# A change to a kernel

A Trainium2 kernel in Tile for eight cores. Each change is traced through the code before it is run; then its result is given, and at the end why.

## The inputs

From the reference program:

~~~python
kernel_name = 'mk_adaln_d1_jaxref_r8_d4ba2e'
~~~

The reference program's inputs, by name, type and shape, before any split over the cores:

~~~text
L0_attn_hidden_states: bfloat16 [4, 512, 256]
L0_attn_W_in: bfloat16 [3080, 256]
L0_attn_conv_w: bfloat16 [2560, 4]
L0_attn_conv_b: bfloat16 [2560]
L0_attn_A: bfloat16 [8]
L0_attn_D: bfloat16 [8]
L0_attn_dt_bias: bfloat16 [8]
L0_attn_norm_weight: bfloat16 [512]
L0_attn_W_out: bfloat16 [256, 512]
L0_ffn_factors: bfloat16 [8, 256, 256]
L0_ffn_bias: bfloat16 [256]
L0_c: bfloat16 [4, 256]
L0_wmod: bfloat16 [256, 1536]
~~~

## The kernel

This version passes the check below. Lines that stand in the diff are not repeated here, as marked.

~~~python
import numpy as np
import ml_dtypes
import concourse.bass as bass
import concourse.tile as tile
from concourse import mybir
from concourse.libnrt import PhysicalAddress, get_fabric, logical_to_physical_core_id
BF = mybir.dt.bfloat16
# ... lines 8 to 14 stand in the diff
    ab = ("core_a", "core_b")
    return {
        "L0_attn_hidden_states": (ab, None, None),
        "L0_c": (ab, None),
        "L0_attn_A": ("hbm",),
        "L0_attn_D": ("hbm",),
        "L0_attn_dt_bias": ("hbm",),
        "L0_attn_norm_weight": ("hbm",),
        "L0_attn_W_out": (None, "hbm"),
# ... lines 24 to 38 stand in the diff
    x_d = ins["L0_attn_hidden_states"]
    win = ins["L0_attn_W_in"]
    cw_d, cb_d = ins["L0_attn_conv_w"], ins["L0_attn_conv_b"]
# ... lines 42 to 411 stand in the diff
                    cc.remote_dma(gath[:, tau, r, :], fin[:, tau, :], remote_sem=cc.sems[2 + tau], pid=dst.pnc, routing_id=dst.rid, dma_engine_mask=mask)
                    if r == 0:
                        n = 0
                        for q in range(8):
# ... lines 416 to 423 stand in the diff
~~~

## The check

Each version is built for the chip and then run in the instruction-level simulator with its race detector on. The run must end, and the outputs must be finite and agree with the reference within bounds. A version can fail by a data race, a semaphore race, a deadlock, NaN or inf, wrong values, a read of memory that it has not written, or a refusal by the build. The simulator fills memory that was never written with NaN and refuses most reads of bytes that still belong to an earlier tile. Tile gives a tile its slot at its first write; tiles of one tag take their slots in the order in which the code first writes them, while other ready work may be reordered; a deadlock over slots is found when the kernel is built. The race detector takes semaphore waits and drains, with what follows from them, as order. Queue order serves between TensorE's matmuls and transposes, except in the row-tile case below; on another engine it does not order a compute instruction's write after an earlier compute instruction's read, whatever the distance. It also counts as data races, when nothing orders them, two engines on one PSUM bank and 32-partition quadrant, reads included; two matmuls from different row tiles of one tiling mode into one bank and quadrant; and two Pool instructions in which different Q7 cores both read or both write the same 16 partitions, the cores being counted from each operand's start partition. A wait on an engine's compute instruction covers its earlier compute instructions. Most reads of SBUF or PSUM bytes last written under another tensor's name are refused, padding included.

## Change 1, to the kernel above

~~~diff
--- before.py
+++ after.py
@@ -8,7 +8,7 @@
 F32 = mybir.dt.float32
 ACT = mybir.ActivationFunctionType
 ALU = mybir.AluOpType
-AX = mybir.AxisListType
+ENG = mybir.EngineType
 P = 128
 EPS = 1e-5
 def input_shard_spec():
@@ -24,15 +24,17 @@
     }
 def _mask(a, b):
     return get_fabric().get_dma_mask(a.rid, int(a.se_id), b.rid, int(b.se_id))
-def _core_table():
-    t = np.zeros((2, P, 3 * P), np.float32)
-    for h in range(2):
-        for j in range(P):
-            t[h, (h * 64 + j) % P, j] = 1.0
-        for j in range(64):
-            t[h, h * 64 + j, P + j] = 1.0
-            t[h, h * 64 + j, 2 * P + 64 + j] = 1.0
-    return t.reshape(2 * P, 3 * P).astype(ml_dtypes.bfloat16)
+def _consts():
+    i = np.arange(P)
+    t = np.zeros((P, 5 * P + 2), np.float32)
+    t[:, 0:P] = np.eye(P)
+    t[:, P : 2 * P] = i[:, None] <= i[None, :]
+    t[:, 2 * P : 3 * P] = i[:, None] > i[None, :]
+    t[:, 3 * P : 4 * P] = np.where(i[None, :] < i[:, None], -1e30, 0.0)
+    t[:, 4 * P : 5 * P] = 1.0
+    t[:64, 5 * P] = 1.0 / 64
+    t[64:, 5 * P + 1] = 1.0 / 64
+    return t.astype(ml_dtypes.bfloat16)
 def kernel(tc: tile.TileContext, ins: dict, outs: list) -> None:
     nc = tc.nc
     V, S, G, T = nc.vector, nc.scalar, nc.gpsimd, nc.tensor
@@ -42,370 +44,423 @@
     wmod = ins["L0_wmod"]
     fac = ins["L0_ffn_factors"]
     out = outs[0]
-    table = nc.inline_tensor(_core_table(), name="core_table")
+    table = nc.inline_tensor(_consts(), name="const_table")
     with (
         tc.sbuf_pool(name="sb", bufs=1) as sb,
-        tc.psum_pool(name="ps", bufs=8) as psp,
+        tc.psum_pool(name="ps", bufs=1) as psp,
         nc.allow_non_contiguous_dma(reason="small parameter loads"),
         nc.allow_low_precision(reason="bf16 operands"),
+        tc.manual_schedule(engines={ENG.PE, ENG.Activation, ENG.DVE}),
     ):
         def st(shape, dt, name):
             return sb.tile(shape, dt, name=name)
-        def ps(name, dt=F32):
-            return psp.tile([P, 512 if dt == F32 else 1024], dt, name=name, tag="ps")
+        BUFS = {"pp": 2, "cp": 3, "m": 2, "y": 1}
+        def ps(tag, name, dt=F32):
+            return psp.tile([P, 512 if dt == F32 else 1024], dt, name=name, tag=tag, bufs=BUFS[tag])
+        def mm(o, lhsT, rhs, start, stop):
+            T.matmul(o, lhsT=lhsT, rhs=rhs, start=start, stop=stop, skip_group_check=True)
+        early = tc.manual_schedule(engines={ENG.Pool, ENG.SP})
+        early.__enter__()
+        S.preload_act_table_set("natural_log_exp_and_others")
         x_sb = st([P, 4, 256], BF, "x_sb")
         xv = x_d[0].rearrange("(c p) d -> p c d", p=P)
         nc.sync.dma_start(out=x_sb[:, 0:2, :], in_=xv[:, 0:2, :])
         nc.scalar.dma_start(out=x_sb[:, 2:4, :], in_=xv[:, 2:4, :])
         c_sb = st([P, 2], BF, "c_sb")
         nc.gpsimd.dma_start(out=c_sb[:], in_=ins["L0_c"][0].rearrange("(k p) -> p k", p=P))
+        tab = st([P, 5 * P + 2], BF, "tab")
+        nc.scalar.dma_start(out=tab[:], in_=table[:, :])
+        ident, upper, lower = tab[:, 0:P], tab[:, P : 2 * P], tab[:, 2 * P : 3 * P]
+        neg, ones, blk = tab[:, 3 * P : 4 * P], tab[:, 4 * P : 5 * P], tab[:, 5 * P : 5 * P + 2]
         wm = st([P, 2, 1536], BF, "wm")
         wmv = wmod.rearrange("(k p) e -> p k e", p=P)
         nc.scalar.dma_start(out=wm[:, :, 0:512], in_=wmv[:, :, 0:512])
-        pid = nc.sync.partition_id()
-        hh = pid % 2
+        hs = nc.sync.partition_id() % 2
         w_sb = st([P, 12, 256], BF, "w_sb")
         wdt_sb = st([4, 256], BF, "wdt_sb")
-        nc.sync.dma_start(out=wdt_sb[:], in_=win[bass.ds(hh * 4 + 3072, 4), :])
-        nc.sync.dma_start(
-            out=w_sb[:, 0:2, :],
-            in_=win[bass.ds(hh * 256 + 512, 256), :].rearrange("(t p) d -> p t d", p=P),
-        )
-        nc.sync.dma_start(
-            out=w_sb[:, 2:6, :],
-            in_=win[bass.ds(hh * 512 + 1024, 512), :].rearrange("(t p) d -> p t d", p=P),
-        )
-        cw = st([P, 10, 4], BF, "cw")
-        cbias_b = st([P, 10], BF, "cbias_b")
-        for t0, n, base, step in ((0, 2, 0, 256), (2, 4, 512, 512), (6, 4, 1536, 512)):
+        nc.sync.dma_start(out=wdt_sb[:], in_=win[bass.ds(hs * 4 + 3072, 4), :])
+        for t0, n, base, step in ((0, 2, 512, 256), (2, 4, 1024, 512), (6, 4, 2048, 512), (10, 2, 0, 256)):
             nc.sync.dma_start(
-                out=cw[:, t0 : t0 + n, :],
-                in_=cw_d[bass.ds(hh * step + base, n * P), :].rearrange("(t p) k -> p t k", p=P),
+                out=w_sb[:, t0 : t0 + n, :],
+                in_=win[bass.ds(hs * step + base, n * P), :].rearrange("(t p) d -> p t d", p=P),
             )
-            nc.sync.dma_start(
-                out=cbias_b[:, t0 : t0 + n],
-                in_=cb_d[bass.ds(hh * step + base, n * P)].rearrange("(t p) -> p t", p=P),
-            )
-        nc.sync.dma_start(
-            out=w_sb[:, 6:10, :],
-            in_=win[bass.ds(hh * 512 + 2048, 512), :].rearrange("(t p) d -> p t d", p=P),
-        )
-        nc.sync.dma_start(
-            out=w_sb[:, 10:12, :],
-            in_=win[bass.ds(hh * 256, 256), :].rearrange("(t p) d -> p t d", p=P),
-        )
-        tab = st([P, 3 * P], BF, "tab")
-        nc.sync.dma_start(out=tab[:], in_=table[bass.ds(hh * P, P), :])
-        ab = st([P, 8], BF, "ab")
-        nc.gpsimd.dma_start(out=ab[:, 0:4], in_=ins["L0_attn_dt_bias"][:].partition_broadcast(P))
-        nc.gpsimd.dma_start(out=ab[:, 4:8], in_=ins["L0_attn_A"][:].partition_broadcast(P))
-        dcol_b = st([P, 2], BF, "dcol_b")
-        for h2 in range(2):
-            nc.gpsimd.dma_start(
-                out=dcol_b[h2 * 64 : h2 * 64 + 64, :],
-                in_=ins["L0_attn_D"].rearrange("(r h) -> h r", h=2)[h2].partition_broadcast(64),
-            )
-        nw_b = st([P, 2], BF, "nw_b")
-        nc.gpsimd.dma_start(out=nw_b[:], in_=ins["L0_attn_norm_weight"].rearrange("(k p) -> p k", p=P))
         wout_sb = st([P, 2, 256], BF, "wout_sb")
-        nc.scalar.dma_start(out=wout_sb[:], in_=ins["L0_attn_W_out"].rearrange("(k p) e -> p k e", p=P))
-        nc.scalar.dma_start(out=wm[:, :, 512:1536], in_=wmv[:, :, 512:1536])
-        fb = st([1, 256], BF, "fb")
-        nc.gpsimd.dma_start(out=fb[:], in_=ins["L0_ffn_bias"].rearrange("(o d) -> o d", o=1))
+        nc.sync.dma_start(out=wout_sb[:], in_=ins["L0_attn_W_out"].rearrange("(k p) e -> p k e", p=P))
+        nc.sync.dma_start(out=wm[:, :, 512:1536], in_=wmv[:, :, 512:1536])
         fac_sb = st([P, 8, 2, 256], BF, "fac_sb")
         facv = fac.rearrange("r (k p) e -> p r k e", p=P)
-        nc.scalar.dma_start(out=fac_sb[:, 0:4], in_=facv[:, 0:4])
-        nc.scalar.dma_start(out=fac_sb[:, 4:8], in_=facv[:, 4:8])
-        ident = st([P, P], BF, "ident")
-        ones = st([P, P], BF, "ones")
-        upper = st([P, P], BF, "upper")
-        lower = st([P, P], BF, "lower")
-        neg = st([P, 4, P], BF, "neg")
-        V.memset(ones[:], 1.0)
-        G.affine_select(out=ident[:], in_=ones[:], compare_op=ALU.is_equal, fill=0.0, base=0, pattern=[[-1, P]], channel_multiplier=1)
-        G.affine_select(out=upper[:], in_=ones[:], compare_op=ALU.is_ge, fill=0.0, base=0, pattern=[[1, P]], channel_multiplier=-1)
-        G.affine_select(out=lower[:], in_=ones[:], compare_op=ALU.is_gt, fill=0.0, base=0, pattern=[[-1, P]], channel_multiplier=1)
-        V.memset(neg[:], 0.0)
-        G.affine_select(out=neg[:], in_=neg[:], compare_op=ALU.is_ge, fill=-30000.0, base=0, pattern=[[0, 4], [1, P]], channel_multiplier=-1)
+        xo_sb = st([P, 2, 256], BF, "xo_sb")
+        nc.sync.dma_start(out=xo_sb[:], in_=x_d[0][bass.ds(hs * 256, 256), :].rearrange("(t p) d -> p t d", p=P))
+        for q in range(2):
+            nc.sync.dma_start(out=fac_sb[:, 4 * q : 4 * q + 4], in_=facv[:, 4 * q : 4 * q + 4])
+        pre = st([P, 10, 515], BF, "pre")
+        epsb = st([P, 1], F32, "epsb")
+        G.memset(epsb[:], EPS)
+        ab = st([P, 12], BF, "ab")
+        G.dma_start(out=ab[:, 0:4], in_=ins["L0_attn_dt_bias"][:].partition_broadcast(P))
+        G.dma_start(out=ab[:, 4:8], in_=ins["L0_attn_A"][:].partition_broadcast(P))
+        hg = nc.gpsimd.partition_id() % 2
+        cwr = st([10, 640], BF, "cwr")
+        cwv = cw_d.rearrange("(r c) k -> r (c k)", c=P)
+        cbv = cb_d.rearrange("(r c) -> r c", c=P)
+        for t0, n, base, step in ((0, 2, 0, 2), (2, 4, 4, 4), (6, 4, 12, 4)):
+            G.dma_start(out=cwr[t0 : t0 + n, 0:512], in_=cwv[bass.ds(hg * step + base, n), :])
+            G.dma_start(out=cwr[t0 : t0 + n, 512:640], in_=cbv[bass.ds(hg * step + base, n), :])
+        G.memset(pre[:, :, 0:3], 0.0)
+        G.dma_start(out=ab[:, 8:12], in_=ins["L0_attn_D"][:].partition_broadcast(P))
+        nw_b = st([P, 2], BF, "nw_b")
+        G.dma_start(out=nw_b[:], in_=ins["L0_attn_norm_weight"].rearrange("(k p) -> p k", p=P))
+        fb = st([1, 256], BF, "fb")
+        G.dma_start(out=fb[:], in_=ins["L0_ffn_bias"].rearrange("(o d) -> o d", o=1))
         mhalf = st([P, 16], F32, "mhalf")
-        V.memset(mhalf[:], -0.5)
+        G.memset(mhalf[:], -0.5)
+        def rsqrt(dst, src, name):
+            lg = st([P, src.shape[-1]], F32, name + "_lg")
+            S.activation(lg[:], src, ACT.Ln, bias=epsb[:, 0:1])
+            S.activation(dst, lg[:], ACT.Exp, scale=-0.5)
+        mv = st([P, 4, 2], F32, "ln1_mv")
+        rs1 = st([P, 4], F32, "ln1_rs")
+        st6 = st([P, 4, 6], F32, "ln1_st")
+        for g in range(2):
+            for c in (2 * g, 2 * g + 1):
+                V.bn_stats(st6[:, c, :], x_sb[:, c, :])
+            for c in (2 * g, 2 * g + 1):
+                V.bn_aggr(mv[:, c, :], st6[:, c, :])
+            rsqrt(rs1[:, 2 * g : 2 * g + 2], mv[:, 2 * g : 2 * g + 2, 1], f"ln1_{g}")
         ce = st([P, 2], F32, "ce")
         S.activation(ce[:], c_sb[:], ACT.Exp, scale=-1.0)
+        sc = st([P, 2], BF, "sc")
         V.tensor_scalar(ce[:], ce[:], 1.0, None, op0=ALU.add)
         V.reciprocal(ce[:], ce[:])
-        sc = st([P, 2], BF, "sc")
         V.tensor_tensor(sc[:], ce[:], c_sb[:], op=ALU.mult)
-        mod_ps = ps("mod_ps")
-        def mod_cols(j0, j1):
-            for j in range(j0, j1):
-                for k in range(2):
-                    T.matmul(mod_ps[:, j : j + 1], lhsT=wm[:, k, j * P : (j + 1) * P], rhs=sc[:, k : k + 1], start=(k == 0), stop=(k == 1))
-        mod_cols(0, 4)
-        ca1 = st([P, 2], F32, "ca1")
-        sa = st([P, 2], F32, "sa")
-        V.tensor_scalar(ca1[:], mod_ps[:, 2:4], 1.0, None, op0=ALU.add)
-        V.tensor_copy(sa[:], mod_ps[:, 0:2])
-        def layernorm(src_aps, n, tagname):
-            stats = st([P, n, 6], F32, tagname + "_st")
-            mv = st([P, n, 2], F32, tagname + "_mv")
-            rs = st([P, n], F32, tagname + "_rs")
-            for i in range(n):
-                V.bn_stats(stats[:, i, :], src_aps[i])
-                V.bn_aggr(mv[:, i, :], stats[:, i, :])
-            G.tensor_scalar(rs[:], mv[:, :, 1], EPS, None, op0=ALU.add)
-            G.tensor_tensor(rs[:], rs[:], mhalf[:, 0:n], op=ALU.pow)
-            return mv, rs
+        mod_ps = ps("m", "mod_ps")
+        for j in range(4):
+            for k in range(2):
+                mm(mod_ps[:, j : j + 1], wm[:, k, j * P : (j + 1) * P], sc[:, k : k + 1], k == 0, k == 1)
+        xn = st([P, 4, 256], BF, "xn")
+        xT = ps("pp", "xT", BF)
+        for c in range(4):
+            V.tensor_scalar(xn[:, c, :], x_sb[:, c, :], mv[:, c, 0:1], rs1[:, c : c + 1], op0=ALU.subtract, op1=ALU.mult)
+            for k in range(2):
+                T.transpose(xT[:, k * 512 + c * P : k * 512 + (c + 1) * P], xn[:, c, k * P : (k + 1) * P], ident)
+        msa = st([P, 4], F32, "msa")
+        V.tensor_copy(msa[:, 0:2], mod_ps[:, 0:2])
+        V.tensor_scalar(msa[:, 2:4], mod_ps[:, 2:4], 1.0, None, op0=ALU.add)
         hT = st([P, 2, 512], BF, "hT")
-        xn = st([P, 4, 256], BF, "xn")
-        for g in range(2):
-            mv, rs = layernorm([x_sb[:, 2 * g + i, :] for i in range(2)], 2, f"ln1_{g}")
-            tp = ps(f"xT{g}", BF)
-            for i in range(2):
-                c = 2 * g + i
-                V.tensor_scalar(xn[:, c, :], x_sb[:, c, :], mv[:, i, 0:1], rs[:, i : i + 1], op0=ALU.subtract, op1=ALU.mult)
-                for k in range(2):
-                    T.transpose(tp[:, k * 256 + i * P : k * 256 + (i + 1) * P], xn[:, c, k * P : (k + 1) * P], ident[:])
-            for k in range(2):
-                V.tensor_scalar(hT[:, k, g * 256 : (g + 1) * 256], tp[:, k * 256 : (k + 1) * 256], ca1[:, k : k + 1], sa[:, k : k + 1], op0=ALU.mult, op1=ALU.add)
+        V.tensor_scalar(hT[:, 0, :], xT[:, 0:512], msa[:, 2:3], msa[:, 0:1], op0=ALU.mult, op1=ALU.add)
+        S.activation(hT[:, 1, :], xT[:, 512:1024], ACT.Identity, bias=msa[:, 1:2], scale=msa[:, 3:4])
         wT = st([P, 2, 12 * P], BF, "wT")
         wdtT = st([P, 2, 4], BF, "wdtT")
-        dps = ps("dps", BF)
+        dps = ps("y", "dps", BF)
         for k in range(2):
             T.transpose(dps[:, k * 4 : k * 4 + 4], wdt_sb[:, k * P : (k + 1) * P], ident[0:4, 0:4])
         V.tensor_copy(wdtT[:], dps[:, 0:8].rearrange("p (k e) -> p k e", k=2))
-        def load_w(t0, n, eng):
-            wp = ps(f"wp{t0}", BF)
+        def load_w(t0, n, eng, tag):
+            wp = ps(tag, f"wp{t0}", BF)
             for k in range(2):
                 for i in range(n):
-                    T.transpose(wp[:, (k * n + i) * P : (k * n + i + 1) * P], w_sb[:, t0 + i, k * P : (k + 1) * P], ident[:])
+                    T.transpose(wp[:, (k * n + i) * P : (k * n + i + 1) * P], w_sb[:, t0 + i, k * P : (k + 1) * P], ident)
             src = wp[:, 0 : 2 * n * P].rearrange("p (k e) -> p k e", k=2)
             dst = wT[:, :, t0 * P : (t0 + n) * P]
-            if eng is S:
-                S.copy(dst, src)
-            else:
-                V.tensor_copy(dst, src)
-        load_w(0, 2, V)
-        load_w(2, 4, S)
-        load_w(6, 4, V)
-        load_w(10, 2, S)
-        dt_ps = ps("dt_ps")
+            (S.copy if eng is S else V.tensor_copy)(dst, src)
+        load_w(0, 2, S, "cp")
+        dt_ps = ps("m", "dt_ps")
         for c in range(4):
             for k in range(2):
-                T.matmul(dt_ps[:, c * 4 : c * 4 + 4], lhsT=hT[:, k, c * P : (c + 1) * P], rhs=wdtT[:, k, :], start=(k == 0), stop=(k == 1))
-        dtr = st([P, 16], F32, "dtr")
-        V.tensor_tensor(dtr[:].rearrange("p (c h) -> p c h", h=4), dt_ps[:, 0:16].rearrange("p (c h) -> p c h", h=4), ab[:, 0:4].unsqueeze(1).broadcast_to([P, 4, 4]), op=ALU.add)
-        dte = st([P, 16], F32, "dte")
+                mm(dt_ps[:, c * 4 : c * 4 + 4], hT[:, k, c * P : (c + 1) * P], wdtT[:, k, :], k == 0, k == 1)
+        load_w(2, 4, S, "cp")
+        dtr = st([P, 4, 4], F32, "dtr")
+        V.tensor_tensor(dtr[:], dt_ps[:, 0:16].rearrange("p (c h) -> p c h", h=4), ab[:, 0:4].unsqueeze(1).broadcast_to([P, 4, 4]), op=ALU.add)
+        dte = st([P, 4, 4], F32, "dte")
         V.scalar_tensor_tensor(dte[:], dtr[:], -1.0, dtr[:], op0=ALU.mult, op1=ALU.min)
         S.activation(dte[:], dte[:], ACT.Exp)
         S.activation(dte[:], dte[:], ACT.Ln, bias=1.0)
-        dt = st([P, 16], F32, "dt")
+        dt = st([P, 4, 4], F32, "dt")
         V.scalar_tensor_tensor(dt[:], dtr[:], 0.0, dte[:], op0=ALU.max, op1=ALU.add)
-        a_f = st([P, 16], F32, "a_f")
-        V.tensor_tensor(a_f[:].rearrange("p (c h) -> p c h", h=4), dt[:].rearrange("p (c h) -> p c h", h=4), ab[:, 4:8].unsqueeze(1).broadcast_to([P, 4, 4]), op=ALU.mult)
-        a_b = st([P, 16], BF, "a_b")
-        V.tensor_copy(a_b[:], a_f[:])
-        cs_ps = ps("cs_ps")
-        T.matmul(cs_ps[:, 0:16], lhsT=upper[:], rhs=a_b[:], start=True, stop=True)
-        T.matmul(cs_ps[:, 16:32], lhsT=lower[:], rhs=a_b[:], start=True, stop=True)
-        T.matmul(cs_ps[:, 32:48], lhsT=ones[:], rhs=a_b[:], start=True, stop=True)
-        E = st([P, 48], F32, "E")
-        S.activation(E[:], cs_ps[:, 0:48], ACT.Exp)
-        R = st([P, 4, 4, P], BF, "R")
-        L = st([P, 4, 4, P], BF, "L")
-        for h in range(4):
+        a_b = st([P, 4, 4], BF, "a_b")
+        an_b = st([P, 4, 4], BF, "an_b")
+        V.tensor_tensor(a_b[:], dt[:], ab[:, 4:8].unsqueeze(1).broadcast_to([P, 4, 4]), op=ALU.mult)
+        V.tensor_scalar(an_b[:], a_b[:], -1.0, None, op0=ALU.mult)
+        cwt = st([P, 4, 10], BF, "cwt")
+        cbias = st([P, 10], F32, "cbias")
+        def conv_cols():
+            cps = ps("y", "cps", BF)
+            for k in range(4):
+                T.transpose(cps[:, k * 10 : (k + 1) * 10], cwr[:, k : 512 : 4], ident[0:10, 0:10])
+            T.transpose(cps[:, 40:50], cwr[:, 512:640], ident[0:10, 0:10])
+            V.tensor_copy(cwt[:], cps[:, 0:40].rearrange("p (k t) -> p k t", k=4))
+            V.tensor_copy(cbias[:], cps[:, 40:50])
+        diag = st([P, 10, 4, P], BF, "diag")
+        def make_diag(t):
+            G.affine_select(
+                out=diag[:, t],
+                in_=cwt[:, :, t : t + 1].broadcast_to([P, 4, P]),
+                compare_op=ALU.is_equal, fill=0.0, base=0, pattern=[[0, 4], [-1, P]], channel_multiplier=1,
+            )
+        def in_proj(t, eng):
+            pp = ps("pp", f"pp{t}")
+            for k in range(2):
+                mm(pp[:], wT[:, k, t * P : (t + 1) * P], hT[:, k, :], k == 0, k == 1)
+            (S.copy if eng is S else V.tensor_copy)(pre[:, t, 3:515], pp[:])
+        xbc = st([P, 10, 512], BF, "xbc")
+        def conv(t):
+            cp = ps("cp", f"cp{t}")
+            for k in range(4):
+                mm(cp[:], diag[:, t, k, :], pre[:, t, k : k + 512], k == 0, k == 3)
+            S.activation(xbc[:, t, :], cp[:], ACT.Silu, bias=cbias[:, t : t + 1])
+        sz = st([P, 2, 512], BF, "sz")
+        def z_proj(r):
+            zp = ps("pp", f"zp{r}")
+            for k in range(2):
+                mm(zp[:], wT[:, k, (10 + r) * P : (11 + r) * P], hT[:, k, :], k == 0, k == 1)
+            S.activation(sz[:, r, :], zp[:], ACT.Silu)
+        ecs = st([P, 4, 384], BF, "ecs")
+        L = st([P, 4, 512], BF, "L")
+        def seg(h):
+            sg = ps("cp", f"seg{h}")
             for c in range(4):
-                V.tensor_scalar(R[:, h, c, :], upper[:], a_f[:, c * 4 + h : c * 4 + h + 1], None, op0=ALU.mult)
-            sg = ps(f"seg{h}")
-            T.matmul(sg[:], lhsT=ident[:], rhs=neg[:].rearrange("p a b -> p (a b)"), start=True, stop=False)
-            T.matmul(sg[:], lhsT=lower[:], rhs=R[:, h].rearrange("p a b -> p (a b)"), start=False, stop=True)
-            S.activation(L[:, h].rearrange("p a b -> p (a b)"), sg[:], ACT.Exp)
-        cwf = st([P, 10, 4], F32, "cwf")
-        V.tensor_copy(cwf[:], cw[:])
-        cbias = st([P, 10], F32, "cbias")
-        V.tensor_copy(cbias[:], cbias_b[:])
-        diag = st([P, 10, 4, P], BF, "diag")
-        for t in range(10):
-            for k in range(4):
-                e = G if t >= 4 else V
-                e.tensor_scalar(diag[:, t, k, :], ident[:], cwf[:, t, k : k + 1], None, op0=ALU.mult)
-        pre = st([P, 10, 515], BF, "pre")
-        G.memset(pre[:, :, 0:3], 0.0)
-        xbc = st([P, 10, 512], BF, "xbc")
-        for t in (0, 1, 2, 6, 3, 7, 4, 8, 5, 9):
-            pp = ps(f"pp{t}")
-            for k in range(2):
-                T.matmul(pp[:], lhsT=wT[:, k, t * P : (t + 1) * P], rhs=hT[:, k, :], start=(k == 0), stop=(k == 1))
-            if t >= 6:
-                S.copy(pre[:, t, 3:515], pp[:])
-            else:
-                V.tensor_copy(pre[:, t, 3:515], pp[:])
-            cp = ps(f"cp{t}")
-            for k in range(4):
-                T.matmul(cp[:], lhsT=diag[:, t, k, :], rhs=pre[:, t, k : k + 512], start=(k == 0), stop=(k == 3))
-            S.activation(xbc[:, t, :], cp[:], ACT.Silu, bias=cbias[:, t : t + 1])
-        sz = st([P, 4, 256], BF, "sz")
-        for g in range(2):
-            zp = ps(f"zp{g}")
-            for i in range(2):
-                c = 2 * g + i
-                for k in range(2):
-                    T.matmul(zp[:, i * 256 : (i + 1) * 256], lhsT=hT[:, k, c * P : (c + 1) * P], rhs=wT[:, k, 10 * P : 12 * P], start=(k == 0), stop=(k == 1))
-            S.activation(sz[:, 2 * g : 2 * g + 2, :].rearrange("p a b -> p (a b)"), zp[:], ACT.Silu)
-        mod2 = ps("mod2")
-        def mod_cols2(j, col):
-            for k in range(2):
-                T.matmul(mod2[:, col : col + 1], lhsT=wm[:, k, j * P : (j + 1) * P], rhs=sc[:, k : k + 1], start=(k == 0), stop=(k == 1))
+                mm(sg[:, c * P : (c + 1) * P], a_b[:, c, h : h + 1].broadcast_to([P, P]), upper, c == 0, c == 3)
+            S.activation(ecs[:, h, :], sg[:, P:512], ACT.Exp)
+            sg3 = sg[:].rearrange("p (c l) -> p c l", c=4)
+            mm(sg3, upper, an_b[:, :, h : h + 1].broadcast_to([P, 4, P]), False, False)
+            mm(sg3, ident, neg.unsqueeze(1).broadcast_to([P, 4, P]), False, True)
+            S.activation(L[:, h, :], sg[:], ACT.Exp)
+        E = st([P, 6, 4], F32, "E")
+        def decays():
+            cs = ps("m", "cs_ps")
+            mm(cs[:, 0:4], lower, a_b[:, 0, :], True, True)
+            mm(cs[:, 4:12], lower, a_b[:, 0:2, :], True, True)
+            mm(cs[:, 4:8], ones, a_b[:, 1, :], False, True)
+            mm(cs[:, 12:24], lower, a_b[:, 0:3, :], True, True)
+            mm(cs[:, 12:16], ones, a_b[:, 1, :], False, True)
+            mm(cs[:, 12:20].rearrange("p (a h) -> p a h", a=2), ones, a_b[:, 2:3, :].broadcast_to([P, 2, 4]), False, True)
+            S.activation(E[:].rearrange("p a h -> p (a h)"), cs[:, 0:24], ACT.Exp)
+        conv_cols()
+        for t in (0, 2, 6, 3, 7, 1, 4, 8, 5, 9):
+            make_diag(t)
+        in_proj(0, V)
+        in_proj(2, V)
+        decays()
+        seg(0)
+        load_w(6, 4, V, "cp")
+        in_proj(6, V)
+        seg(1)
+        in_proj(3, V)
+        seg(2)
+        in_proj(7, V)
+        load_w(10, 2, V, "cp")
+        seg(3)
+        S.preload_act_table_set("silu_and_others")
+        dD = st([P, 2, P], BF, "dD")
+        for h2 in range(2):
+            G.affine_select(
+                out=dD[h2 * 64 : h2 * 64 + 64, :, :],
+                in_=ab[h2 * 64 : h2 * 64 + 64, 8 + h2 : 12 : 2].unsqueeze(2).broadcast_to([64, 2, P]),
+                compare_op=ALU.is_equal, fill=0.0, base=h2 * 64, pattern=[[0, 2], [-1, P]], channel_multiplier=1,
+            )
+        xdt = st([P, 2, 4, P], BF, "xdt")
+        xdec = st([P, 2, 6, P], BF, "xdec")
+        def x_tokens(r):
+            xt = ps("m", f"xt{r}", BF)
+            for c in range(4):
+                T.transpose(xt[:, c * P : (c + 1) * P], xbc[:, r, c * P : (c + 1) * P], ident)
+            V.tensor_tensor(
+                xdt[:, r].rearrange("p c (h q) -> p c h q", h=2), xt[:, 0:512].rearrange("p (c h q) -> p c h q", c=4, h=2),
+                dt[:, :, 2 * r : 2 * r + 2].unsqueeze(3).broadcast_to([P, 4, 2, 64]), op=ALU.mult,
+            )
+            for off, n in ((0, 1), (1, 2), (3, 3)):
+                G.tensor_tensor(
+                    xdec[:, r, off : off + n].rearrange("p c (h q) -> p c h q", h=2), xdt[:, r, 0:n].rearrange("p c (h q) -> p c h q", h=2),
+                    E[:, off : off + n, 2 * r : 2 * r + 2].unsqueeze(3).broadcast_to([P, n, 2, 64]), op=ALU.mult,
+                )
+        bt = st([P, 4, 3, P], BF, "bt")
+        def b_tokens(h):
+            b_ps = ps("m", f"b_ps{h}", BF)
+            for c in range(3):
+                T.transpose(b_ps[:, c * P : (c + 1) * P], xbc[:, 2 + h, c * P : (c + 1) * P], ident)
+            V.tensor_copy(bt[:, h].rearrange("p a b -> p (a b)"), b_ps[:, 0:384])
+        M = st([P, 4, 512], BF, "M")
+        Cs = st([P, 4, 384], BF, "Cs")
+        def scores(h):
+            g_ps = ps("m", f"g_ps{h}")
+            for c in range(4):
+                mm(g_ps[:, c * P : (c + 1) * P], xbc[:, 2 + h, c * P : (c + 1) * P], xbc[:, 6 + h, c * P : (c + 1) * P], True, True)
+            G.tensor_tensor(Cs[:, h, :], xbc[:, 6 + h, P:512], ecs[:, h, :], op=ALU.mult)
+            V.tensor_tensor(M[:, h, :], g_ps[:], L[:, h, :], op=ALU.mult)
+        prev = st([P, 2, 3, P], BF, "prev")
+        def states(r):
+            sp = ps("m", f"s_ps{r}")
+            for off, n in ((0, 1), (1, 2), (3, 3)):
+                for h2 in range(2):
+                    for i in range(n):
+                        mm(sp[:, (n - 1) * P + h2 * 64 : (n - 1) * P + h2 * 64 + 64], bt[:, 2 * r + h2, i, :], xdec[:, r, off + i, h2 * 64 : h2 * 64 + 64], i == 0, i == n - 1)
+            V.tensor_copy(prev[:, r].rearrange("p c q -> p (c q)"), sp[:, 0:384])
+        yz = st([P, 2, 512], F32, "yz")
+        sq = st([P, 2, 512], BF, "sq")
+        rsb = st([P, 2, 8], BF, "rsb")
+        yn = st([P, 2, 512], BF, "yn")
+        def y_pair(r):
+            y = ps("y", f"y{r}")
+            mm(y[:], dD[:, r, :], xbc[:, r, :], True, True)
+            for h2 in range(2):
+                h = 2 * r + h2
+                lo = h2 * 64
+                for c in range(1, 4):
+                    mm(y[lo : lo + 64, c * P : (c + 1) * P], prev[:, r, c - 1, lo : lo + 64], Cs[:, h, (c - 1) * P : c * P], False, True)
+                for c in range(4):
+                    mm(y[lo : lo + 64, c * P : (c + 1) * P], xdt[:, r, c, lo : lo + 64], M[:, h, c * P : (c + 1) * P], False, True)
+            return y
+        def y_gate(r, y):
+            V.tensor_tensor(yz[:, r, :], y[:], sz[:, r, :], op=ALU.mult)
+            S.activation(sq[:, r, :], yz[:, r, :], ACT.Square)
+        def y_var(r):
+            vp = ps("m", f"var{r}")
+            for c in range(4):
+                mm(vp[:, 2 * c : 2 * c + 2], sq[:, r, c * P : (c + 1) * P], blk, True, True)
+            return vp
+        def y_bcast(r):
+            bc = ps("m", f"bc{r}")
+            for h2 in range(2):
+                for c in range(4):
+                    mm(bc[h2 * 64 : h2 * 64 + 64, c * P : (c + 1) * P], rsb[:, r, 2 * c + h2 : 2 * c + h2 + 1].broadcast_to([P, 64]), ident, True, True)
+            V.tensor_tensor(yn[:, r, :], yz[:, r, :], bc[:], op=ALU.mult)
+        in_proj(1, V)
+        conv(0)
+        in_proj(4, V)
+        conv(2)
+        x_tokens(0)
+        in_proj(8, V)
+        conv(6)
+        b_tokens(0)
+        in_proj(5, V)
+        conv(3)
+        scores(0)
+        in_proj(9, V)
+        conv(7)
+        b_tokens(1)
+        z_proj(0)
+        conv(1)
+        scores(1)
+        states(0)
+        conv(4)
+        y0 = y_pair(0)
+        y_gate(0, y0)
+        x_tokens(1)
+        conv(8)
+        vp0 = y_var(0)
+        rtmp = st([P, 8], F32, "rtmp")
+        V.tensor_scalar(rtmp[:], vp0[:, 0:8], EPS, None, op0=ALU.add)
+        G.tensor_tensor(rsb[:, 0, :], rtmp[:], mhalf[:, 0:8], op=ALU.pow)
+        b_tokens(2)
+        z_proj(1)
+        conv(5)
+        scores(2)
+        y_bcast(0)
+        conv(9)
+        S.preload_act_table_set("natural_log_exp_and_others")
+        b_tokens(3)
+        states(1)
+        scores(3)
+        y1 = y_pair(1)
+        mod2 = ps("pp", "mod2")
         for i, j in enumerate((4, 5, 6, 7, 8, 9)):
-            mod_cols2(j, i)
-        scb = st([P, 2, P], BF, "scb")
-        V.tensor_copy(scb[:], sc[:].unsqueeze(2).broadcast_to([P, 2, P]))
+            for k in range(2):
+                mm(mod2[:, i : i + 1], wm[:, k, j * P : (j + 1) * P], sc[:, k : k + 1], k == 0, k == 1)
         for k in range(2):
-            T.matmul(mod2[:, 256:512], lhsT=scb[:, k, :], rhs=wm[:, k, 1280:1536], start=(k == 0), stop=(k == 1))
-        sbv = st([P, 2], F32, "sbv")
+            mm(mod2[:, 256:512], sc[:, k : k + 1].broadcast_to([P, P]), wm[:, k, 1280:1536], k == 0, k == 1)
+        mods = st([P, 6], F32, "mods")
+        V.tensor_copy(mods[:], mod2[:, 0:6])
+        gbm = st([P, 256], F32, "gbm")
+        V.tensor_copy(gbm[:], mod2[:, 256:512])
+        sbv = mods[:, 2:4]
         cb1 = st([P, 2], F32, "cb1")
-        V.tensor_copy(sbv[:], mod2[:, 2:4])
-        V.tensor_scalar(cb1[:], mod2[:, 4:6], 1.0, None, op0=ALU.add)
-        def half_gate(src, n, name):
-            g = st([P, n], F32, name + "_g")
+        V.tensor_scalar(cb1[:], mods[:, 4:6], 1.0, None, op0=ALU.add)
+        def half_gate(g, n, name):
             m = st([P, n], F32, name + "_m")
             s = st([P, n], F32, name + "_s")
             o = st([P, n], F32, name + "_o")
-            V.tensor_copy(g[:], src)
-            V.scalar_tensor_tensor(m[:], g[:], -1.0, g[:], op0=ALU.mult, op1=ALU.max)
-            V.tensor_scalar(s[:], g[:], 0.0, 0.5, op0=ALU.is_ge, op1=ALU.subtract)
+            V.scalar_tensor_tensor(m[:], g, -1.0, g, op0=ALU.mult, op1=ALU.max)
+            V.tensor_scalar(s[:], g, 0.0, 0.5, op0=ALU.is_ge, op1=ALU.subtract)
             V.scalar_tensor_tensor(o[:], m[:], 0.25, s[:], op0=ALU.max, op1=ALU.mult)
             return o
-        ga = half_gate(mod2[:, 0:2], 2, "ga")
-        gb = half_gate(mod2[:, 256:512], 256, "gb")
+        ga = half_gate(mods[:, 0:2], 2, "ga")
+        gb = half_gate(gbm[:], 256, "gb")
         gbias = st([1, 256], BF, "gbias")
         V.scalar_tensor_tensor(gbias[:], gb[0:1, :], 2.0, fb[:], op0=ALU.mult, op1=ALU.mult)
         for k in range(2):
             V.tensor_scalar(wout_sb[:, k, :], wout_sb[:, k, :], ga[:, k : k + 1], 2.0, op0=ALU.mult, op1=ALU.mult)
         nwf = st([P, 2], F32, "nwf")
         V.tensor_copy(nwf[:], nw_b[:])
-        wo_ps = ps("wo_ps", BF)
+        wo_ps = ps("m", "wo_ps", BF)
         woT = st([P, 2, 256], BF, "woT")
         for r in range(2):
             for k in range(2):
-                T.transpose(wo_ps[:, r * 256 + k * P : r * 256 + (k + 1) * P], wout_sb[:, k, r * P : (r + 1) * P], ident[:])
+                T.transpose(wo_ps[:, r * 256 + k * P : r * 256 + (k + 1) * P], wout_sb[:, k, r * P : (r + 1) * P], ident)
             V.tensor_scalar(woT[:, r, :], wo_ps[:, r * 256 : (r + 1) * 256], nwf[:, r : r + 1], None, op0=ALU.mult)
-        f_ps = ps("f_ps")
-        for r in range(8):
-            T.matmul(f_ps[:], lhsT=ident[:], rhs=fac_sb[:, r].rearrange("p a b -> p (a b)"), start=(r == 0), stop=(r == 7))
+        y_gate(1, y1)
+        vp1 = y_var(1)
+        rsqrt(rsb[:, 1, :], vp1[:, 0:8], "gn1")
+        y_bcast(1)
+        f_ps = ps("pp", "f_ps")
         fT = st([P, 2, 256], BF, "fT")
-        for k in range(2):
-            V.scalar_tensor_tensor(fT[:, k, :], f_ps[:, k * 256 : (k + 1) * 256], 2.0 * 8.0 ** -0.5, gb[:], op0=ALU.mult, op1=ALU.mult)
-        dcol = st([P, 2], F32, "dcol")
-        V.tensor_copy(dcol[:], dcol_b[:])
-        dD = st([P, 2, P], BF, "dD")
-        for r in range(2):
-            G.tensor_scalar(dD[:, r, :], ident[:], dcol[:, r : r + 1], None, op0=ALU.mult)
-        xt_ps = ps("xt_ps", BF)
-        for c in range(4):
-            for r in range(2):
-                T.transpose(xt_ps[:, c * 256 + r * P : c * 256 + (r + 1) * P], xbc[:, r, c * P : (c + 1) * P], ident[:])
-        xdt = st([P, 4, 4, 64], BF, "xdt")
-        xdec = st([P, 3, 4, 64], BF, "xdec")
-        V.tensor_tensor(xdt[:].rearrange("p c h q -> p (c h) q"), xt_ps[:].rearrange("p (a q) -> p a q", q=64), dt[:].unsqueeze(2).broadcast_to([P, 16, 64]), op=ALU.mult)
-        G.tensor_tensor(xdec[:].rearrange("p c h q -> p (c h) q"), xdt[:, 0:3].rearrange("p c h q -> p (c h) q"), E[:, 16:28].unsqueeze(2).broadcast_to([P, 12, 64]), op=ALU.mult)
-        M = st([P, 4, 4, P], BF, "M")
-        bt = st([P, 4, 3, P], BF, "bt")
-        for h in range(4):
-            g_ps = ps(f"g_ps{h}")
-            for c in range(4):
-                T.matmul(g_ps[:, c * P : (c + 1) * P], lhsT=xbc[:, 2 + h, c * P : (c + 1) * P], rhs=xbc[:, 6 + h, c * P : (c + 1) * P], start=True, stop=True)
-            V.tensor_tensor(M[:, h].rearrange("p a b -> p (a b)"), g_ps[:], L[:, h].rearrange("p a b -> p (a b)"), op=ALU.mult)
-            b_ps = ps(f"b_ps{h}", BF)
-            for c in range(3):
-                T.transpose(b_ps[:, c * P : (c + 1) * P], xbc[:, 2 + h, c * P : (c + 1) * P], ident[:])
-            S.copy(bt[:, h].rearrange("p a b -> p (a b)"), b_ps[:, 0:384])
-        s_ps = [ps("s_ps0"), ps("s_ps1")]
-        def s_view(c):
-            return s_ps[c // 2][:, (c % 2) * 256 : (c % 2) * 256 + 256]
-        for c in range(3):
-            for h in range(4):
-                T.matmul(s_view(c)[:, h * 64 : (h + 1) * 64], lhsT=bt[:, h, c, :], rhs=xdec[:, c, h, :], start=True, stop=True)
-        prev = st([P, 3, 4, 64], BF, "prev")
-        run = st([P, 3, 256], F32, "run")
-        V.tensor_copy(run[:, 0, :], s_view(0))
-        for c in (1, 2):
-            V.tensor_tensor(run[:, c, :].rearrange("p (h q) -> p h q", q=64), run[:, c - 1, :].rearrange("p (h q) -> p h q", q=64), E[:, 32 + c * 4 : 36 + c * 4].unsqueeze(2).broadcast_to([P, 4, 64]), op=ALU.mult)
-            V.tensor_tensor(run[:, c, :], run[:, c, :], s_view(c), op=ALU.add)
-        V.tensor_copy(prev[:].rearrange("p c h q -> p c (h q)"), run[:])
+        gath = st([P, 2, 8, 256], BF, "gath")
+        G.memset(gath[:].bitcast(F32), 0.0)
+        early.__exit__(None, None, None)
+        ht = nc.tensor.partition_id() % 2
         groups = [list(range(8))]
         land = st([P, 2, 256], BF, "land")
-        gath = st([P, 2, 8, 256], BF, "gath")
-        G.memset(gath[:], 0.0)
         send = st([P, 2, 256], BF, "send")
         fin = st([P, 2, 256], BF, "fin")
+        ov = out.rearrange("b (h t p) d -> t p (b h) d", h=2, t=2)
         with tc.collective(replica_groups=groups, shared_outs=[land[:], gath[:]], sems=4) as cc:
             for tau in range(2):
-                yown = st([P, 2, P], BF, f"yown{tau}")
-                ypeer = st([P, 2, P], BF, f"ypeer{tau}")
-                for i in range(2):
-                    c = 2 * tau + i
-                    yd = ps(f"yd{c}")
-                    for r in range(2):
-                        T.matmul(yd[:, r * P : (r + 1) * P], lhsT=xbc[:, r, c * P : (c + 1) * P], rhs=dD[:, r, :], start=True, stop=True, skip_group_check=True)
-                        for h in (2 * r, 2 * r + 1):
-                            T.matmul(yd[:, h * 64 : (h + 1) * 64], lhsT=M[:, h, c, :], rhs=xdt[:, c, h, :], start=False, stop=True, skip_group_check=True)
-                    y = st([P, 256], F32, f"y{c}")
-                    if c > 0:
-                        for h in range(4):
-                            T.matmul(yd[:, 256 + h * 64 : 256 + (h + 1) * 64], lhsT=xbc[:, 6 + h, c * P : (c + 1) * P], rhs=prev[:, c - 1, h, :], start=True, stop=True, skip_group_check=True)
-                        V.tensor_tensor(y[:].rearrange("p (h q) -> p h q", q=64), yd[:, 256:512].rearrange("p (h q) -> p h q", q=64), E[:, c * 4 : c * 4 + 4].unsqueeze(2).broadcast_to([P, 4, 64]), op=ALU.mult)
-                        V.tensor_tensor(y[:], y[:], yd[:, 0:256], op=ALU.add)
-                        V.tensor_tensor(y[:], y[:], sz[:, c, :], op=ALU.mult)
-                    else:
-                        V.tensor_tensor(y[:], yd[:, 0:256], sz[:, c, :], op=ALU.mult)
-                    sq = st([P, 256], F32, f"sq{c}")
-                    S.activation(sq[:], y[:], ACT.Square)
-                    ss = st([P, 4], F32, f"ss{c}")
-                    V.tensor_reduce(ss[:], sq[:].rearrange("p (h q) -> p h q", q=64), axis=AX.X, op=ALU.add)
-                    G.tensor_scalar(ss[:], ss[:], 1.0 / 64, EPS, op0=ALU.mult, op1=ALU.add)
-                    G.tensor_tensor(ss[:], ss[:], mhalf[:, 0:4], op=ALU.pow)
-                    yn = st([P, 256], BF, f"yn{c}")
-                    V.tensor_tensor(yn[:].rearrange("p (h q) -> p h q", q=64), y[:].rearrange("p (h q) -> p h q", q=64), ss[:].unsqueeze(2).broadcast_to([P, 4, 64]), op=ALU.mult)
-                    yt_ps = ps(f"yt{c}", BF)
-                    for r in range(2):
-                        T.transpose(yt_ps[:, r * P : (r + 1) * P], yn[:, r * P : (r + 1) * P], tab[:, 0:P])
-                    src = yt_ps[:, 0:256].rearrange("p (r o l) -> p r o l", r=2, o=2)
-                    V.tensor_copy(ypeer[:, :, i * 64 : i * 64 + 64], src[:, :, 1, :])
-                    S.copy(yown[:, :, i * 64 : i * 64 + 64], src[:, :, 0, :])
-                pp_ps = ps(f"peer{tau}")
+                pp_ps = ps("cp", f"peer{tau}")
                 for r in range(2):
-                    T.matmul(pp_ps[:, 0:256], lhsT=ypeer[:, r, :], rhs=woT[:, r, :], start=(r == 0), stop=(r == 1))
+                    mm(pp_ps[:, 0:256], yn[:, r, bass.ds((1 - ht) * 256 + tau * P, P)], woT[:, r, :], r == 0, r == 1)
                 V.tensor_copy(send[:, tau, :], pp_ps[:, 0:256])
-                for arm in tc.SwitchCoreId([mybir.EngineType.Pool], n=128):
+                for arm in tc.SwitchCoreId([ENG.Pool], n=128):
                     r = arm.logical % 8
                     dst = PhysicalAddress.from_phys(logical_to_physical_core_id(arm.logical - r + (r ^ 1), arm.node_id_4))
                     mask = _mask(arm.pa, dst)
                     cc.remote_dma(land[:, tau, :], send[:, tau, :], remote_sem=cc.sems[tau], pid=dst.pnc, routing_id=dst.rid, dma_engine_mask=mask)
+            o_all = []
+            for tau in range(2):
+                o_ps = ps("cp", f"o_ps{tau}")
+                mm(o_ps[:, 0:256], ident, xo_sb[:, tau, :], True, False)
+                for r in range(2):
+                    mm(o_ps[:, 0:256], yn[:, r, bass.ds(ht * 256 + tau * P, P)], woT[:, r, :], False, False)
+                o_all.append(o_ps)
+            for r in range(8):
+                mm(f_ps[:], ident, fac_sb[:, r].rearrange("p a b -> p (a b)"), r == 0, r == 7)
+            for k in range(2):
+                V.scalar_tensor_tensor(fT[:, k, :], f_ps[:, k * 256 : (k + 1) * 256], 2.0 * 8.0 ** -0.5, gb[:], op0=ALU.mult, op1=ALU.mult)
+            for tau in range(2):
                 cc.wait_inc(cc.sems[tau], 16, acquire=[land[:, tau, :]])
-                o_ps = ps(f"o_ps{tau}")
-                o = o_ps[:, 0:256]
-                for i in range(2):
-                    T.matmul(o, lhsT=tab[:, P * (1 + i) : P * (2 + i)], rhs=x_sb[:, 2 * tau + i, :], start=(i == 0), stop=False)
-                for r in range(2):
-                    T.matmul(o, lhsT=yown[:, r, :], rhs=woT[:, r, :], start=False, stop=False)
-                T.matmul(o, lhsT=ident[:], rhs=land[:, tau, :], start=False, stop=True)
-                mv, rs = layernorm([o], 1, f"ln2_{tau}")
+            for tau in range(2):
+                o = o_all[tau][:, 0:256]
+                mm(o, ident, land[:, tau, :], False, True)
+                s6 = st([P, 6], F32, f"ln2s{tau}")
+                mv2 = st([P, 2], F32, f"ln2m{tau}")
+                rs = st([P, 1], F32, f"ln2r{tau}")
+                V.bn_stats(s6[:], o)
+                V.bn_aggr(mv2[:], s6[:])
+                rsqrt(rs[:], mv2[:, 1:2], f"ln2_{tau}")
                 xn2 = st([P, 256], BF, f"xn2_{tau}")
-                V.tensor_scalar(xn2[:], o, mv[:, 0, 0:1], rs[:, 0:1], op0=ALU.subtract, op1=ALU.mult)
+                V.tensor_scalar(xn2[:], o, mv2[:, 0:1], rs[:, 0:1], op0=ALU.subtract, op1=ALU.mult)
                 x1 = st([P, 256], F32, f"x1_{tau}")
                 S.copy(x1[:], o)
-                t2 = ps(f"t2_{tau}", BF)
+                t2 = ps("m", f"t2_{tau}", BF)
                 h2 = st([P, 2, P], BF, f"h2_{tau}")
-                f2 = ps(f"f2_{tau}")
+                f2 = ps("pp", f"f2_{tau}")
                 for k in range(2):
-                    T.transpose(t2[:, k * P : (k + 1) * P], xn2[:, k * P : (k + 1) * P], ident[:])
+                    T.transpose(t2[:, k * P : (k + 1) * P], xn2[:, k * P : (k + 1) * P], ident)
+                V.tensor_scalar(h2[:, 0, :], t2[:, 0:P], cb1[:, 0:1], sbv[:, 0:1], op0=ALU.mult, op1=ALU.add)
+                S.activation(h2[:, 1, :], t2[:, P : 2 * P], ACT.Identity, bias=sbv[:, 1:2], scale=cb1[:, 1:2])
+                mm(f2[:, 0:256], ones[0:1, :], gbias[:], True, False)
                 for k in range(2):
-                    V.tensor_scalar(h2[:, k, :], t2[:, k * P : (k + 1) * P], cb1[:, k : k + 1], sbv[:, k : k + 1], op0=ALU.mult, op1=ALU.add)
-                T.matmul(f2[:, 0:256], lhsT=ones[0:1, :], rhs=gbias[:], start=True, stop=False)
-                for k in range(2):
-                    T.matmul(f2[:, 0:256], lhsT=h2[:, k, :], rhs=fT[:, k, :], start=False, stop=(k == 1))
+                    mm(f2[:, 0:256], h2[:, k, :], fT[:, k, :], False, k == 1)
                 V.tensor_tensor(fin[:, tau, :], f2[:, 0:256], x1[:], op=ALU.add)
-                for arm in tc.SwitchCoreId([mybir.EngineType.Pool], n=128):
+                for arm in tc.SwitchCoreId([ENG.Pool], n=128):
                     r = arm.logical % 8
                     dst = PhysicalAddress.from_phys(logical_to_physical_core_id(arm.logical - r, arm.node_id_4))
                     mask = _mask(arm.pa, dst)
@@ -416,8 +471,5 @@
                             src = PhysicalAddress.from_phys(logical_to_physical_core_id(arm.logical + q, arm.node_id_4))
                             n += bin(_mask(src, arm.pa)).count("1")
                         cc.wait_inc(cc.sems[2 + tau], n, acquire=[gath[:, tau]])
-                for i in range(2):
-                    ov = out.rearrange("b (c h l) d -> c l b h d", h=2, l=64)
-                    src = gath[i * 64 : i * 64 + 64, tau].rearrange("p (b h) d -> p b h d", h=2)
-                    for h in range(2):
-                        (nc.sync, nc.scalar)[h].dma_start(out=ov[2 * tau + i][:, :, h, :], in_=src[:, :, h, :])
+                for h in range(2):
+                    (nc.sync, nc.scalar)[h].dma_start(out=ov[tau][:, 4 * h : 4 * h + 4, :], in_=gath[:, tau, 4 * h : 4 * h + 4, :])
~~~

### Trace

1. The hunks, in order.
 - The `AX` alias gives way to `ENG`, and `_core_table` to `_consts`, a bf16 [128, 642] table.
 - PSUM becomes four tags: pp 2, cp 3, m 2, y 1.
 - `manual_schedule` covers PE, Activation and DVE. `early` adds Pool and SP.
 - Loads move to other queues, and `cwr` is transposed on PE.
 - Layernorm rsqrt uses Ln and Exp.
 - `diag` and `dD` come from `G.affine_select`.
 - Decays, `seg`, states and y are rebuilt, y with channels on partitions.
 - The peer and own products slice `yn` by a PE register.
 - The collective tail sends both halves first. The output DMAs are regrouped.

2. PSUM slots. 2+3+2+1 = 8 tiles of 2 KiB, which is eight banks. Tag y goes dps, cps, y0, y1. y1 is first written after `y_gate(0, y0)` is issued on DVE, so its release depends on earlier work. Tag pp ends pp9, zp0, zp1, mod2, f_ps, f2_0, f2_1. mod2 needs zp0's Silu, f2_0 needs the two mod2 copies, and f2_1 needs the fT reads. Tag cp ends peer0, peer1, o_ps0, o_ps1: o_ps0 takes cp9's slot and o_ps1 takes peer0's after the send copy. None waits on a later instruction in a fixed queue.

3. Could the fixed queues lock? PE reaches `conv_cols` after dt_ps. Its transposes need the cwr DMAs, which stand early on Pool, before any diagonal. Pool then waits for `cwt`, which DVE copies right after. The diagonals are made as 0, 2, 6, 3, 7, 1, 4, 8, 5, 9, and the convs run in that same order. xdec(0) needs xdt(0) from DVE and E from ACT, both earlier. `states(0)` on PE comes after them. Both sends precede both land waits. The order is acyclic.

4. Accumulation in `seg`. c = 0 starts and clears the bank's bits. c = 1, 2, 3 write columns 128, 256 and 384 with clear bits, so they overwrite, as the Trainium skill's PSUM page states. The result is cs[l]. ACT reads columns 128..511 into `ecs`, then PE adds -cs[s] and -1e30 where l < s. The two PE writes must wait for the ACT read of that tile, and Tile tracks it. exp(-1e30) is 0, so no NaN arises.

5. `decays`: the second start at columns 4..11 clears bits but leaves columns 0..3's data. `ones` times a1 adds on 4..7, whose bits the previous matmul set. The third start handles 12..23 alike: 12..15 gains a1 and a2, 16..19 gains a2. E rows 0; 1, 2; 3, 4, 5 are the decays for one, two and three chunks. xdec offsets 0, 1 and 3 match, and `states` writes columns (n-1)*128. Each group ends before the next start.

6. `y_pair`: the dD matmul starts over all 128 partitions and 512 columns. The halves at partitions 0 and 64 accumulate without start, so all bits are set. For r = 1, h2 = 1, c = 3: prev[:, 1, 2, 64:128] with Cs columns 256..383 lands in y[64:128, 384:512]. Indices agree. `y_var` gives the mean by token and `y_bcast` spreads it through `ident`; both fit.

7. Inputs before reads. `pre[:, :, 0:3]` is memset on Pool and the rest is written by DVE. `epsb` is memset before the first Ln. `cwr` rows 0..9 get columns 0..511 and 512..639. gath is zeroed in full through the F32 view. `xo_sb` is loaded whole. No read meets unwritten bytes. Transposed outputs of 10 bf16 columns start at multiples of 20 bytes, so pairs stay aligned.

8. Operands: no Pool operand lies in PSUM, each DVE instruction has at most one PSUM tensor, and matmul operands are bf16. `mm(cs[:, 4:12], lower, a_b[:, 0:2, :])` gives eight columns against a 2x4 view. The counts agree; whether the builder wants equal ranks is not shown.

9. Tail indices: `(1 - ht) * 256 + tau * P` picks the peer's tokens and `ht * 256` the own ones, matching xo_sb rows hs*256. `ov` is t, p, (b h), d, the r order of gath. Values agree.

10. Pool operands that do not start at partition 0. The dD loop writes `dD[h2 * 64 : h2 * 64 + 64, :, :]`. For h2 = 0, counted from the start partition, cores 0..3 write partitions 0..63. For h2 = 1 the start is 64, so cores 0..3 write 64..127; core 0 writes 64..79. The preceding `make_diag(9)` writes `diag[:, 9]` on 128 partitions, so there core 4 writes 64..79. Is that pair ordered? The check names two Pool instructions in which different cores both write the same 16 partitions. It lists both-read as well, so it reads as a rule on partitions rather than bytes.

11. Looking for an order between them: dD reads `ab`, written by DMA, and writes a fresh tile. Its data dependency is the DMA into `ab[:, 8:12]`, which says nothing of make_diag(9). The reader of diag 9 is `conv(9)` on PE, far later. dD has no tensor in common with diag, so no data edge asks for a wait. The Trainium skill's GPSIMD page says that consecutive Pool instructions are not a barrier between Q7 cores, so queue order does not close it. After dD, xdec(0) waits on DVE's xdt(0), which does not depend on dD either. The pair stands unordered on the printed lines, unless Tile adds a wait of its own for Pool core maps, which is not shown.

12. Weighing: arithmetic, slots, queue order and first writes close. The remaining exposure is the 64-partition select at partition 64 beside full-height Pool writes. If the detector needs shared bytes, diag and dD are distinct tiles and it would pass; the wording favours partitions. The forecast is a data race on the Pool instructions around `dD`, with a pass as the near alternative.

Verdict before the run: it fails with a data race (chance of passing: 46 in 100).

### Result

The version passed the check.

## Why change 1 passed

A near version was refused by the build:

~~~text
AssertionError: matmul: the stationary operand (lhsT) lowers to [[16, 128], [1, 2], [0, 64]], which must be a [K, M] pattern with exactly one free dimension (got 3 dims including the partition dim); slice or rearrange lhsT so its free dims merge (the compiler back end: "RHS AP can only have one free dimension")
~~~

From that version to this one:

~~~diff
--- before.py
+++ after.py
@@ -321,6 +321,7 @@
         def y_bcast(r):
             bc = ps("m", f"bc{r}")
-            for c in range(4):
-                mm(bc[:, c * P : (c + 1) * P], rsb[:, r, 2 * c : 2 * c + 2].unsqueeze(2).broadcast_to([P, 2, 64]), ident, True, True)
+            for h2 in range(2):
+                for c in range(4):
+                    mm(bc[h2 * 64 : h2 * 64 + 64, c * P : (c + 1) * P], rsb[:, r, 2 * c + h2 : 2 * c + h2 + 1].broadcast_to([P, 64]), ident, True, True)
             V.tensor_tensor(yn[:, r, :], yz[:, r, :], bc[:], op=ALU.mult)
         in_proj(1, V)
~~~

The version holds where the near version was refused, at the stationary operand in `y_bcast`. `mm` passes its second argument as `lhsT`, and here that is `rsb[:, r, 2 * c + h2 : 2 * c + h2 + 1].broadcast_to([P, 64])`: 128 partitions, then one free dimension of 64 with step 0. The near version passed `rsb[:, r, 2 * c : 2 * c + 2].unsqueeze(2).broadcast_to([P, 2, 64])`. `rsb` has rows of 16 elements, so this lowers to the message's `[[16, 128], [1, 2], [0, 64]]`. Steps 1 and 0 do not merge, and the builder requires exactly one free dimension. That rule comes from the message.

The split costs eight matmuls instead of four, each with M = 64. The halves write partitions 0..63 and 64..127 of `bc`, thus different quadrants. Within a half, each matmul starts and stops alone on its own 128 columns. By the Trainium skill's PSUM page a start clears bits and leaves data, so the earlier columns survive. All 512 columns are written before `V.tensor_tensor` reads `bc[:]`. The other broadcast stationary operands, from `a_b` and `sc`, also have one free dimension. The build and the simulator accepted this version; no chip run is shown.

The trace in hindsight. Step 12 went wrong. It weighed `make_diag(9)` and the `dD` select as unordered, and let go the wait of Tile's own that step 11 had left open. The check's text speaks of the same 16 partitions, when nothing orders the two; the run shows that this pair was not reported. On the printed code the two `dD` trips write disjoint partitions and read disjoint partitions of `ab`, and no other Pool compute instruction reads `ab`. The likely reason that no race was reported is that Tile added a wait of its own for this pair, which step 11 had left open; no message names it. Step 11's finding that no data edge joins the pair still stands, and the passing version contains that pair.

Step 6 closed `y_bcast` with "both fit" after arithmetic only, and step 8 checked matmul dtypes but not the number of free dimensions of `lhsT`. Writing out the strides would have shown the single free dimension. Step 8's open question, eight columns against a 2x4 view, is answered by the build accepting it.

To carry over. When a matmul's stationary operand becomes a broadcast view, write out its steps and counts and confirm that they merge into one free dimension. Before calling two Pool instructions with different start partitions a race, check whether something orders them, a wait that Tile may add of its own included.
